# A change to a kernel

A Trainium2 kernel in raw Bass. Each change is traced through the code before it is run; then its result is given, and at the end why.

## The inputs

From the reference program:

~~~python
kernel_name = 'mk_audio_tower_d4_tok_audfeat256_r4_e63757'
~~~

The reference program's inputs, by name, type and shape:

~~~text
x: float32 [32, 256, 64]
L0_tok_w: float32 [5, 1, 64]
L0_tok_b: float32 [64]
L0_tok_gamma: float32 [64]
L0_tok_beta: float32 [64]
L0_tok_alpha: float32 [64]
L0_attn_W_alpha: float32 [64, 64]
L0_attn_W_beta: float32 [64, 64]
L0_attn_W_unary: float32 [64, 64]
L0_attn_b_unary: float32 [64]
L0_attn_W_r: float32 [64, 64]
L0_ffn_router_w: float32 [8, 64]
L0_ffn_w1: float32 [8, 64, 64]
L0_ffn_b1: float32 [8, 64]
L0_ffn_w2: float32 [8, 64, 64]
L0_ffn_b2: float32 [8, 64]
L1_attn_W: float32 [64, 64]
L1_ffn_gamma: float32 [64]
L1_ffn_beta: float32 [64]
L1_ffn_Wr: float32 [64, 8]
L1_ffn_br: float32 [8]
L1_ffn_W1: float32 [8, 64, 128]
L1_ffn_b1: float32 [8, 128]
L1_ffn_W2: float32 [8, 128, 64]
L1_ffn_b2: float32 [8, 64]
L2_attn_ln_gamma: float32 [64]
L2_attn_ln_beta: float32 [64]
L2_attn_W_qkv: float32 [768, 64]
L2_attn_W_gate: float32 [256, 64]
L2_attn_b_gate: float32 [256]
L2_attn_W_final: float32 [64, 256]
L2_attn_b_final: float32 [64]
L2_ffn_w1s: float32 [255, 64]
L2_ffn_b1s: float32 [255]
L2_ffn_w2s: float32 [255, 64, 64]
L2_ffn_b2s: float32 [255, 64]
L3_attn_Q: float32 [8, 64, 64]
L3_attn_E: float32 [8, 64, 64]
L3_ffn_Wq_pk: float32 [64, 512]
L3_ffn_pk_keys: float32 [2, 64, 8, 32]
L3_ffn_Wq: float32 [64, 512]
L3_ffn_keys_table: float32 [32768, 64]
L3_ffn_values_table: float32 [32768, 64]
L3_ffn_Wo: float32 [512, 64]
~~~

## The kernel

This version passes the check below. Parts that the changes do not touch are left out, as marked.

~~~python
from contextlib import ExitStack
import numpy as np
import concourse.bass as bass
from concourse import mybir
ALU = mybir.AluOpType
# ... lines 6 to 11 stand in the diff
GS = 4
GROUPS = SEQS // GS
TOK = GS * T
FB = F + 1
EXPERTS = 8
H2, D2 = 8, 32
NODES = 255
TREE_DEPTH = 7
PER = 8
HEADS = 8
KEYS = 64
TOPK = 16
CHUNKS = KEYS * KEYS // 128
# ... lines 25 to 30 stand in the diff
    return {
        "ident": (128, 128), "mean128": (128, 128), "off_diag": (128, 128), "upper": (128, 128),
        "causal": (128, 128),
        "tok_w": (128, TAPS * F), "tok_b": (128, F), "tok_gamma": (128, F), "tok_beta": (128, F),
        "tok_alpha": (128, F),
        "wa": (F, F), "wb": (F, F), "wu": (FB, F), "wr": (F, F),
        "m0_router": (FB, EXPERTS), "m0_w1": (FB, EXPERTS * F), "m0_w2": (128, EXPERTS * F),
# ... lines 38 to 48 left out
def lay_out(inp):
# ... lines 50 to 86 left out
    pack = np.zeros((128, sum(c for _, c in cols.values())), f)
    at = 0
    for name, (nr, nc_) in cols.items():
        assert d[name].shape == (nr, nc_), (name, d[name].shape)
        pack[:nr, at:at + nc_] = d[name]
        at += nc_
    x = np.concatenate([np.zeros((SEQS, 1, F), f), inp["x"], np.zeros((SEQS, 2, F), f)], 1)
    win = np.stack([x[:, k:k + 2 * T:2, :] for k in range(TAPS)], 2)
# ... lines 95 to 101 stand in the diff
        for p in range(2):
            head[h, p * DK:(p + 1) * DK, 64 + p * KEYS:64 + (p + 1) * KEYS] = inp["L3_ffn_pk_keys"][p, :, h, :].T
        head[h, :, 192:256] = inp["L3_ffn_Wq"][:, h * F:(h + 1) * F]
        head[h, :, 256:320] = inp["L3_ffn_Wo"][h * F:(h + 1) * F, :]
    table = np.concatenate([inp["L3_ffn_keys_table"], inp["L3_ffn_values_table"]], 1)
    table = table.reshape(HEADS, CHUNKS, 128, 2 * F).transpose(0, 2, 1, 3).reshape(HEADS, 128, CHUNKS * 2 * F)
    sel = np.zeros((2, KEYS, CHUNKS, 2, KEYS), f)
    for c in range(CHUNKS):
# ... lines 110 to 116 stand in the diff
class Memory:
    pass
def spread(ap, axis, n):
    ap = ap.unsqueeze(axis)
    shape = list(ap.shape)
    shape[axis] = n
    return ap.to_broadcast(shape)
def chain_of(eng, sem):
    count = [0]
    def link(ins):
        count[0] += 1
        ins.then_inc(sem, 1)
        eng.wait_ge(sem, count[0])
    return link
class Norm:
    def __init__(self, m, name, src, dst, turned, bank=0, eps=LN_EPS):
        self.m, self.src, self.dst, self.turned, self.bank, self.eps = m, src, dst, turned, bank, eps
        self.var, self.std = m.sem(f"{name}_var"), m.sem(f"{name}_std")
        if turned is not None:
            self.normed, self.inps, self.ready = (m.sem(f"{name}_{x}") for x in ("normed", "turned_in_psum", "turned"))
    def dve_normalize(self, v, link):
# ... lines 138 to 144 left out
        v.tensor_scalar(m.var[:], m.moments[:, :, 1], self.eps, None, ALU.add).then_inc(self.var, 1)
# ... lines 146 to 159 left out
    def act_copy(self, a):
        a.wait_ge(self.inps, 1)
        a.copy(self.turned[0:F, :], self.m.ps[0:F, self.bank, :]).then_inc(self.ready, 1)
def layer0_tokens(nc, m, g):
    loaded, parts, sums, var, std, own = (m.sem("tok_" + x) for x in (
        "window_loaded", "partial_moments", "moments_in_psum", "var", "std", "dve"))
    with nc.Block() as block:
        @block.sync
        def _(sp):
            sp.dma_start(m.window[:].rearrange("p b k -> p (b k)"), m.dram["win"][g]).then_inc(loaded, 16)
        @block.vector
        def _(v):
            link = chain_of(v, own)
            v.wait_ge(loaded, 16)
# ... lines 174 to 184 left out
            v.tensor_tensor(m.small[:, GS:2 * GS], m.small[:, GS:2 * GS], m.moments[:, :, 1], ALU.add).then_inc(parts, 1)
# ... lines 186 to 189 left out
            v.tensor_scalar(m.var[:], m.var[:], TOK_EPS, None, ALU.add).then_inc(var, 1)
# ... lines 191 to 201 left out
        def _(pe):
            pe.wait_ge(parts, 1)
            pe.matmul(m.ps[:, 0, 0:2 * GS], m.w["mean128"], m.small[:, 0:2 * GS], start=True, stop=True).then_inc(sums, 1)
        @block.scalar
        def _(a):
            a.wait_ge(var, 1)
            a.activation(m.std[:], m.var[:], ACT.Sqrt).then_inc(std, 1)
def layer0_attention(nc, m, g):
    norm = Norm(m, "l0a", m.h, m.n, m.nT)
    proj, copied, scored, masked, mixed, mixed_sb, out, own = (m.sem("l0a_" + x) for x in (
        "projected", "projections_copied", "scores", "scores_masked", "mixed", "mixed_copied", "out", "dve"))
    aT, bT = m.big[0:F, 0, :], m.big[0:F, 1, :]
    un, sT, mixT = m.big[:, 2, 0:GS * F], m.big[:, 3, :], m.big[0:F, 4, :]
    with nc.Block() as block:
        @block.tensor
        def _(pe):
# ... lines 218 to 225 left out
            for b in range(GS):
                at = slice(b * T, (b + 1) * T)
# ... lines 228 to 230 left out
            for b in range(GS):
                at = slice(b * T, (b + 1) * T)
# ... lines 233 to 239 left out
        def _(a):
            norm.act_root(a)
            norm.act_copy(a)
            a.wait_ge(proj, 1)
            a.copy(aT, m.ps[0:F, 1, :]).then_inc(copied, 1)
            a.copy(bT, m.ps[0:F, 2, :]).then_inc(copied, 1)
            a.wait_ge(mixed, 1)
            a.copy(mixT, m.ps[0:F, 5, :]).then_inc(mixed_sb, 1)
        @block.vector
        def _(v):
# ... lines 250 to 260 left out
def mixture(nc, m, which):
# ... lines 262 to 267 left out
    logits, shifted, exped, hidden, acted, out, folded, own = (m.sem(f"{name}_{x}") for x in (
# ... lines 269 to 272 left out
    with nc.Block() as block:
        @block.tensor
        def _(pe):
# ... lines 276 to 294 left out
        def _(a):
            if which:
                first.act_root(a)
            norm.act_root(a)
            norm.act_copy(a)
            a.wait_ge(shifted, 1)
            a.activation(tmp, tmp, ACT.Exp).then_inc(exped, 1)
            for u in range(units):
                a.wait_ge(hidden, u + 1)
                a.activation(act[:, u, :], m.ps[:, 2 + u % 2, :], ACT.Gelu).then_inc(acted, 1)
# ... lines 305 to 342 left out
    proj, copied, scored, maxed, exped, turned, turned_sb, out, own = (m.sem("l1a_" + x) for x in (
        "projected", "projection_copied", "scores", "max", "exp", "probs_turned", "probs_copied", "out", "dve"))
    xT, p, pT = m.big[0:F, 0, :], m.big[:, 1, :], m.big[:, 2, :]
    mx, total = m.small[:, 0:GS], m.small[:, GS:2 * GS]
    scale = F ** -0.5
# ... lines 348 to 394 left out
def layer2_attention(nc, m, g):
    norm = Norm(m, "l2a", m.h, m.n, m.nT, bank=0)
    norm2 = Norm(m, "l2a_own", m.n, m.n2, m.mT, bank=1)
    proj, copied, gated, scored, maxed, exped, vready, mixed, ogated, out, own = (m.sem("l2a_" + x) for x in (
        "projected", "projections_copied", "gate_tanh", "scores", "max", "exp", "values_scaled", "mixed", "gated",
        "out", "dve"))
    qT, kT, gT, og = m.big[:, 0:2, :], m.big[:, 2:4, :], m.big[:, 4:6, :], m.big[:, 6:8, :]
    scale = D2 ** -0.5
    pr = m.probs
    mx, total, rinv = (m.small[:, 16 * i:16 * (i + 1)] for i in range(3))
    with nc.Block() as block:
# ... lines 406 to 449 left out
        def _(a):
# ... lines 451 to 457 left out
            for pair in range(2):
                a.wait_ge(maxed, pair + 1)
                for i in range(16):
                    r, b, s = i // 4, i // 2 % 2, i % 2
                    a.activation(pr[:, pair, r, b, s, :], m.ps[:, 4 * pair + r, (i % 4) * T:(i % 4 + 1) * T], ACT.Exp,
                                 bias=m.l2max[:, pair, i:i + 1], scale=scale,
                                 accum_out=m.l2sum[:, pair, i:i + 1]).then_inc(exped, 1)
        @block.vector
        def _(v):
# ... lines 467 to 485 left out
            for pair in range(2):
                v.wait_ge(exped, 16 * (pair + 1))
                link(v.reciprocal(rinv, m.l2sum[:, pair, :]))
                for b in range(2):
                    vals = m.values[:, 2 * pair + b, :].rearrange("p (s r d) -> p s r d", s=2, r=4)
# ... lines 491 to 499 left out
def layer2_tree(nc, m, g):
    norm = Norm(m, "l2t", m.h, m.n, m.nT)
    scored, absed, acted, product, weighted, summed, own = (m.sem("l2t_" + x) for x in (
        "scores", "abs", "gelu", "products", "weighted", "summed", "dve"))
    right, ind, gate = m.tree[:, 0], m.tree[:, 1], m.tree[:, 2]
    scores = m.ps[:, 0:2, :].rearrange("p k (b n) -> p (k b) n", b=2)
    steps = [(b, c) for b in range(GS) for c in range((NODES + 1) // PER // 2)]
    with nc.Block() as block:
        @block.tensor
        def _(pe):
# ... lines 510 to 515 left out
            for i, (b, c) in enumerate(steps):
                if i >= 3:
                    pe.wait_ge(weighted, i - 2)
                for k in range(2):
                    n = min(PER, NODES - (2 * c + k) * PER) * F
                    at = (2 * c + k) * PER * F
# ... lines 522 to 525 left out
        def _(a):
            norm.act_root(a)
            norm.act_copy(a)
            a.wait_ge(scored, 1)
            a.activation(gate, scores, ACT.Abs).then_inc(absed, 1)
            a.wait_ge(absed, 1)
            a.activation(gate, gate, ACT.Gelu).then_inc(acted, 1)
        @block.vector
        def _(v):
# ... lines 535 to 546 left out
            for i, (b, c) in enumerate(steps):
# ... lines 548 to 551 left out
                v.tensor_tensor(m.weighted[:, i % 3, 0:n, :],
                                m.ps[:, 2 + 2 * (i % 3):4 + 2 * (i % 3), :].rearrange("p k (n f) -> p (k n) f", f=F)[:, 0:n, :],
                                spread(gate[:, b, 2 * c * PER:2 * c * PER + n], 2, F), ALU.mult).then_inc(weighted, 1)
# ... lines 555 to 560 left out
        def _(pool):
            for i, (b, c) in enumerate(steps):
                n = min(2 * PER, NODES - 2 * c * PER)
                pool.wait_ge(weighted, i + 1)
                if c:
                    pool.wait_ge(summed, i)
                    pool.tensor_tensor(m.summed[:, b, 0:n, :], m.summed[:, b, 0:n, :], m.weighted[:, i % 3, 0:n, :],
                                       ALU.add).then_inc(summed, 1)
                else:
                    pool.tensor_copy(m.summed[:, b], m.weighted[:, i % 3]).then_inc(summed, 1)
def layer3_attention(nc, m, g):
    norm = Norm(m, "l3a", m.h, m.n, m.nT)
    proj, copied, evals, ecopied, omega, masked, out, own = (m.sem("l3a_" + x) for x in (
        "queries", "queries_copied", "values", "values_copied", "omega", "omega_masked", "out", "dve"))
    qT = m.big
    with nc.Block() as block:
        @block.tensor
        def _(pe):
# ... lines 579 to 584 left out
            pe.wait_ge(copied, HEADS)
            for b in range(GS):
                nb = m.nT[0:F, b * T:(b + 1) * T]
                if b >= 1:
                    pe.wait_ge(ecopied, b)
                pe.matmul(m.ps[:, 3, :], nb, m.w["a3_e"], start=True, stop=True).then_inc(evals, 1)
                for half in range(2):
                    i = 2 * b + half
                    if i >= 2:
                        pe.wait_ge(masked, i - 1)
# ... lines 595 to 597 left out
                for half in range(2):
                    pe.wait_ge(masked, 2 * b + half + 1)
# ... lines 600 to 605 left out
        def _(a):
            norm.act_root(a)
            norm.act_copy(a)
            for h in range(HEADS):
                a.wait_ge(proj, h + 1)
                a.copy(qT[0:F, h, :], m.ps[0:F, 1 + h % 2, :]).then_inc(copied, 1)
            for b in range(GS):
                a.wait_ge(evals, b + 1)
                if b >= 2:
                    a.wait_ge(out, b - 1)
                a.copy(m.evals[:, b % 2, :], m.ps[:, 3, :]).then_inc(ecopied, 1)
        @block.vector
        def _(v):
            link = chain_of(v, own)
            norm.dve_normalize(v, link).then_inc(norm.normed, 1)
            for b in range(GS):
                for half in range(2):
                    v.wait_ge(omega, 2 * b + half + 1)
                    if b >= 1:
                        v.wait_ge(out, b)
                    v.tensor_tensor(m.omega[:, half, :].rearrange("p (k t) -> p k t", t=T),
                                    m.ps[:, 4 + half, :].rearrange("p (k t) -> p k t", t=T),
                                    spread(m.w["upper"], 1, 4), ALU.mult).then_inc(masked, 1)
            v.wait_ge(out, GS)
            link(v.tensor_tensor(m.h[:], m.h[:], m.ps[:, 6, 0:GS * F].rearrange("p (b f) -> p b f", b=GS), ALU.add))
def layer3_input(nc, m, g):
    norm = Norm(m, "l3i", m.h, m.n, m.nT)
    own, kept = m.sem("l3i_dve"), m.sem("l3i_kept")
    with nc.Block() as block:
        @block.tensor
        def _(pe):
            norm.pe_turn(pe)
        @block.scalar
        def _(a):
            norm.act_root(a)
            a.wait_ge(norm.inps, 1)
            a.copy(m.nT_all[:, bass.ts(g, TOK)], m.ps[0:F, 0, :]).then_inc(kept, 1)
            a.wait_ge(kept, 1)
        @block.vector
        def _(v):
            link = chain_of(v, own)
            norm.dve_normalize(v, link).then_inc(norm.normed, 1)
# ... lines 648 to 824 stand in the diff
        sems = {}
        def sem(name):
# ... lines 827 to 838 stand in the diff
        m.h_all = sb(ctx, "h_all", [128, SEQS * F])
        m.nT_all = sb(ctx, "nT_all", [F, SEQS * T])
        m.big = sb(ctx, "big", [128, 8, TOK])
        cols = pack_columns()
        m.packed = sb(ctx, "packed", [128, sum(c for _, c in cols.values())])
        m.w, at = {}, 0
        for name, (nr, n) in cols.items():
            m.w[name] = m.packed[0:nr, at:at + n]
            at += n
        with ExitStack() as phase:
# ... lines 849 to 863 left out
            m.values = sb(phase, "values", [128, GS, H2 * D2])
# ... lines 865 to 874 left out
            loaded = sem("weights_loaded")
            with nc.Block() as block:
                @block.sync
                def _(sp):
                    sp.dma_start(m.packed[:], pack).then_inc(loaded, 16)
                    sp.dma_start(m.tree_w2[:], tree_w2).then_inc(loaded, 16)
                    sp.wait_ge(loaded, 32)
                @block.vector
                def _(v):
                    v.memset(m.nT[F:FB, :], 1.0)
                    v.memset(m.mT[F:FB, :], 1.0)
                    v.memset(m.ones[:], 1.0)
            with nc.Fori(0, groups) as g:
                for layer in layers:
                    layer(nc, m, g)
                layer3_input(nc, m, g)
                nc.all_engine_barrier(sems_to_clear=used())
# ... lines 892 to 914 stand in the diff
                m.outw = sb(phase, "outw", [128, GS, F])
                loaded = sem("selectors_loaded")
                with nc.Block() as block:
                    @block.sync
# ... lines 919 to 929 stand in the diff
            def _(sp):
                n = groups * GS
                sp.dma_start(out[0:n].rearrange("b t f -> t b f"), m.h_all[:, 0:n * F].rearrange("t (b f) -> t b f", f=F)).then_inc(stored, 16)
                sp.wait_ge(stored, 16)
def kernel(**inputs):
    import concourse.bacc as bacc
# ... lines 936 to 942 stand in the diff
    return r.results[0]["out_dram"]
~~~

## The check

Each version is built for the chip and then run in the instruction-level simulator with its race detector on. The run must end, and the outputs must be finite and agree with the reference within bounds. A version can fail by a data race, a semaphore race, a deadlock, NaN or inf, wrong values, a read of memory that it has not written, or a refusal by the build. The simulator fills memory that was never written with NaN and refuses most reads of bytes that still belong to an earlier tile.

## Change 1, to the kernel above

~~~diff
--- before.py
+++ after.py
@@ -6,6 +6,7 @@
 ACT = mybir.ActivationFunctionType
 AX = mybir.AxisListType
 F32 = mybir.dt.float32
+F16 = mybir.dt.float16
 SEQS, T_IN, F = 32, 256, 64
 T = T_IN // 2
 TAPS = 5
@@ -25,6 +26,10 @@
 DK = 32
 BANKS = 8
 LOWEST = -3.0e38
+PIECE = 8
+SHIFT = 40.0
+EXP_ZERO = -87.3
+SCORE_MIN = -30000.0
 LN_EPS = 1e-5
 TOK_EPS = 1e-3
 def pack_columns():
@@ -95,7 +100,7 @@
     win = win.reshape(GROUPS, GS, T, TAPS * F).transpose(0, 2, 1, 3)
     tree_w2 = np.concatenate([inp["L2_ffn_w2s"].transpose(1, 0, 2).reshape(F, -1),
                               inp["L2_ffn_b2s"].reshape(1, -1)], 0)
-    head = np.zeros((HEADS, F, 320), f)
+    head = np.zeros((HEADS + 1, F, 320), f)
     wq_pk = inp["L3_ffn_Wq_pk"].reshape(F, 2, HEADS, DK)
     for h in range(HEADS):
         head[h, :, 0:64] = wq_pk[:, :, h, :].reshape(F, 64)
@@ -110,7 +115,7 @@
         for j in range(2):
             sel[0, :, c, j, :] = np.eye(KEYS)
             sel[1, 2 * c + j, c, j, :] = 1
-    sel = sel.reshape(128, CHUNKS * 128)
+    sel = sel.reshape(128, CHUNKS * 128).astype(np.float16)
     arrays = {"pack": pack, "win": win.reshape(GROUPS, T, GS * TAPS * F), "tree_w2": tree_w2, "head": head,
               "table": table, "sel": sel}
     return {k: np.ascontiguousarray(v) for k, v in arrays.items()}
@@ -648,177 +653,425 @@
             link(v.tensor_copy(m.h_all[:, bass.ts(g, GS * F)], m.h[:].rearrange("p b f -> p (b f)")))
 LAYERS = [layer0_tokens, layer0_attention, layer0_mixture, layer1_attention, layer1_mixture,
           layer2_attention, layer2_tree, layer3_attention]
-def load_head(nc, m, h):
-    loaded = m.sem("head_loaded")
+def stairs():
+    return [(0, 1, 16), (1, 1, 8), (2, 2, 5), (4, 4, 3), (8, 8, 1)]
+class Memory3:
+    NAMES = ("weights_loaded", "input", "query_in_psum", "query", "attn_query", "scores_in_psum", "scores", "best16",
+             "exp16", "factor", "scores_shifted", "scores_turned", "factor_spread", "high", "low", "factor_copied",
+             "sum", "exp", "weights", "product", "kv", "kv_turned", "values", "masked", "attn_max", "attn_exp",
+             "probs_turned", "probs_copied", "mixed", "mixed_copied", "out", "out_added", "dve", "output_weights")
+    def __init__(self, m, groups, heads):
+        self.m, self.groups, self.heads = m, groups, heads
+        self.s = {n: m.sem("pk_" + n) for n in self.NAMES}
+        self.links = 0
+    def pe_queries(self, pe, k):
+        m, s = self.m, self.s
+        pe.wait_ge(s["weights_loaded"], 16 * k)
+        pe.wait_ge(s["input"], k)
+        if k > 1 or m.backs:
+            pe.wait_ge(s["values"], k)
+            pe.wait_ge(s["masked"], k)
+        pe.matmul(m.ps[0:F, 6, :], m.front[:, 0:64], m.x[:], start=True, stop=True)
+        pe.matmul(m.ps[0:F, 7, :], m.front[:, 192:256], m.x[:], start=True, stop=True).then_inc(s["query_in_psum"], 1)
+    def pe_scores(self, pe, k):
+        m, s = self.m, self.s
+        pe.wait_ge(s["query"], k)
+        for b in range(GS):
+            last = pe.matmul(m.ps[:, 6, b * 128:(b + 1) * 128], m.qT[:, b * T:(b + 1) * T], m.front[:, 64:192],
+                             start=True, stop=True)
+        last.then_inc(s["scores_in_psum"], 1)
+    def pe_turn_scores(self, pe, k):
+        m, s = self.m, self.s
+        pe.wait_ge(s["scores_shifted"], k)
+        for b in range(GS):
+            at = slice(b * T, (b + 1) * T)
+            last = pe.transpose(m.ps[:, 6, at], m.sc[:, at], m.w["ident"])
+        last.then_inc(s["scores_turned"], 1)
+        pe.wait_ge(s["factor"], k)
+        if m.backs:
+            pe.wait_ge(s["out_added"], k)
+        else:
+            pe.wait_ge(s["attn_query"], k)
+        for b in range(GS):
+            at = slice(b * T, (b + 1) * T)
+            last = pe.matmul(m.ps[:, 7, at], m.factor[:, b:b + 1].to_broadcast([128, 128]), m.w["ident"],
+                             start=True, stop=True)
+        last.then_inc(s["factor_spread"], 1)
+    def pe_sum(self, pe, u, c):
+        m, s = self.m, self.s
+        n = u * CHUNKS + c
+        if n >= 4:
+            pe.wait_ge(s["weights"], n - 3)
+        if u == 1 and c == 0:
+            pe.wait_ge(s["high"], 1)
+            pe.wait_ge(s["low"], 1)
+        sel = m.sel[:, c * 128:(c + 1) * 128]
+        pe.matmul(m.ps[:, c % 4, :], sel, m.high[:, u, :], start=True, stop=False)
+        pe.matmul(m.ps[:, c % 4, :], sel, m.low[:, u, :], start=False, stop=True).then_inc(s["sum"], 1)
+    def pe_product(self, pe, u, c):
+        m, s = self.m, self.s
+        if u == 0 and c % PIECE == 0:
+            loaded = m.table_loaded[c // PIECE]
+            pe.wait_ge(loaded, 16)
+            pe.sem_clear(loaded)
+        pe.wait_ge(s["weights"], u * CHUNKS + c + 1)
+        if u == 1 and c == 0:
+            pe.wait_ge(s["kv"], 1)
+        pe.matmul(m.ps[:, 4 + u, :], m.table[:, c * 128:(c + 1) * 128], m.wts[:, (u * CHUNKS + c) % 3, :],
+                  start=c == 0, stop=c == CHUNKS - 1).then_inc(s["product"], 1)
+    def pe_attention_scores(self, pe, k, q):
+        m, s = self.m, self.s
+        pe.wait_ge(s["kv"], k)
+        if k > 1:
+            pe.wait_ge(s["high"], k - 1)
+            pe.wait_ge(s["low"], k - 1)
+            pe.wait_ge(s["factor_copied"], k - 1)
+        for b in range(GS):
+            at = slice(b * T, (b + 1) * T)
+            pe.transpose(m.ps[:, 6, at], m.kvT[:, at], m.w["ident"])
+            last = pe.matmul(m.ps[:, 7, at], m.aT[:, q, at], m.kvT[0:F, at], start=True, stop=True)
+        last.then_inc(s["kv_turned"], 1)
+    def pe_turn_probs(self, pe, k):
+        m, s = self.m, self.s
+        pe.wait_ge(s["attn_exp"], GS * k)
+        if m.fronts:
+            pe.wait_ge(s["attn_query"], k)
+        for b in range(GS):
+            at = slice(b * T, (b + 1) * T)
+            last = pe.transpose(m.ps[:, 7, at], m.probs3[:, at], m.w["ident"])
+        last.then_inc(s["probs_turned"], 1)
+    def pe_mix(self, pe, k):
+        m, s = self.m, self.s
+        pe.wait_ge(s["probs_copied"], k)
+        for b in range(GS):
+            at = slice(b * T, (b + 1) * T)
+            last = pe.matmul(m.ps[0:F, 7, at], m.vals[:, b, :], m.probsT[:, at], start=True, stop=True)
+        last.then_inc(s["mixed"], 1)
+    def pe_out(self, pe, k, q):
+        m, s = self.m, self.s
+        pe.wait_ge(s["mixed_copied"], k)
+        for b in range(GS):
+            last = pe.matmul(m.ps[:, 7, b * F:(b + 1) * F], m.mixT[:, b * T:(b + 1) * T], m.wo[:, q, :],
+                             start=True, stop=True)
+        last.then_inc(s["out"], 1)
+    def act_input(self, a, k, group):
+        m, s = self.m, self.s
+        if k > 1:
+            a.wait_ge(s["query_in_psum"], k - 1)
+        a.copy(m.x[:], m.nT_all[:, bass.ts(group, TOK)]).then_inc(s["input"], 1)
+    def act_queries(self, a, k, q):
+        m, s = self.m, self.s
+        a.wait_ge(s["query_in_psum"], k)
+        a.copy(m.qT[:], m.ps[0:F, 6, :]).then_inc(s["query"], 1)
+        a.copy(m.aT[:, q, :], m.ps[0:F, 7, :]).then_inc(s["attn_query"], 1)
+    def act_scores(self, a, k):
+        m, s = self.m, self.s
+        a.wait_ge(s["scores_in_psum"], k)
+        a.copy(m.sc[:], m.ps[:, 6, :]).then_inc(s["scores"], 1)
+    def act_exp16(self, a, k):
+        m, s = self.m, self.s
+        a.wait_ge(s["best16"], k)
+        a.activation(m.e16[:], m.v16[:], ACT.Exp)
+        a.activation(m.efloor[:], m.floor[:], ACT.Exp, bias=m.shift[:, 1:2]).then_inc(s["exp16"], 1)
+    def act_high(self, a, k, q):
+        m, s = self.m, self.s
+        a.wait_ge(s["scores_turned"], k)
+        a.copy(m.high[:, q, :], m.ps[:, 6, :]).then_inc(s["high"], 1)
+    def act_exp(self, a, u, c):
+        m, s = self.m, self.s
+        n = u * CHUNKS + c
+        a.wait_ge(s["sum"], n + 1)
+        if n >= 3:
+            a.wait_ge(s["weights"], n - 2)
+        a.activation(m.exps[:, n % 3, :], m.ps[:, c % 4, :], ACT.Exp, bias=m.shift[:, 0:1]).then_inc(s["exp"], 1)
+    def act_attention(self, a, k):
+        m, s = self.m, self.s
+        a.wait_ge(s["attn_max"], k)
+        for b in range(GS):
+            at = slice(b * T, (b + 1) * T)
+            a.activation(m.probs3[:, at], m.msk[:, at], ACT.Exp, bias=m.amax[:, b:b + 1], scale=F ** -0.5,
+                         accum_out=m.asum[:, b:b + 1]).then_inc(s["attn_exp"], 1)
+    def act_probs(self, a, k):
+        m, s = self.m, self.s
+        a.wait_ge(s["probs_turned"], k)
+        a.copy(m.probsT[:], m.ps[:, 7, :]).then_inc(s["probs_copied"], 1)
+    def act_mixed(self, a, k):
+        m, s = self.m, self.s
+        a.wait_ge(s["mixed"], k)
+        a.copy(m.mixT[:], m.ps[0:F, 7, :]).then_inc(s["mixed_copied"], 1)
+    def link(self, v, ins):
+        self.links += 1
+        ins.then_inc(self.s["dve"], 1)
+        v.wait_ge(self.s["dve"], self.links)
+    def dve_weights(self, v, u, c):
+        m, s = self.m, self.s
+        n = u * CHUNKS + c
+        v.wait_ge(s["exp"], n + 1)
+        if n >= 3:
+            v.wait_ge(s["product"], n - 2)
+        v.scalar_tensor_tensor(m.wts[:, n % 3, :], m.ps[:, c % 4, :], 0.0, m.exps[:, n % 3, :], ALU.is_ge,
+                               ALU.mult).then_inc(s["weights"], 1)
+    def scores_by_half(self):
+        return self.m.sc[:].rearrange("p (i k) -> p i k", k=KEYS)
+    def dve_first8(self, v, k, half):
+        m, s = self.m, self.s
+        v.wait_ge(s["scores"], k)
+        for i in range(half * GS, (half + 1) * GS):
+            last = v.max(m.top[:, i, 0:8], self.scores_by_half()[:, i, :])
+        self.link(v, last)
+    def dve_strike8(self, v, half):
+        m = self.m
+        for i in range(half * GS, (half + 1) * GS):
+            last = v.match_replace(out=m.rest[:, i, :], in_to_replace=m.top[:, i, 0:8],
+                                   in_values=self.scores_by_half()[:, i, :], imm_value=LOWEST)
+        self.link(v, last)
+    def dve_second8(self, v, half):
+        m = self.m
+        for i in range(half * GS, (half + 1) * GS):
+            last = v.max(m.top[:, i, 8:16], m.rest[:, i, :])
+        self.link(v, last)
+    def dve_candidates(self, v):
+        m = self.m
+        self.link(v, v.tensor_tensor(m.topd[:], m.top[:], m.top[:, :, 0:1].to_broadcast([128, 2 * GS, TOPK]), ALU.subtract))
+        pairs = m.topd[:].rearrange("p (b s) r -> p b s r", s=2)
+        at = 0
+        for a0, na, nb in stairs():
+            last = v.tensor_tensor(m.cand[:, :, at:at + na * nb].rearrange("p b (x y) -> p b x y", x=na),
+                                   spread(pairs[:, :, 0, a0:a0 + na], 3, nb), spread(pairs[:, :, 1, 0:nb], 2, na), ALU.add)
+            at += na * nb
+        self.link(v, last)
+    def dve_best16(self, v, part):
+        m = self.m
+        for b in range(GS):
+            if part == 0:
+                last = v.max(m.v16[:, b, 0:8], m.cand[:, b, :])
+            elif part == 1:
+                last = v.match_replace(out=m.cand2[:, b, :], in_to_replace=m.v16[:, b, 0:8], in_values=m.cand[:, b, :],
+                                       imm_value=LOWEST)
+            else:
+                last = v.max(m.v16[:, b, 8:16], m.cand2[:, b, :])
+        self.link(v, last)
+    def dve_floor(self, v, k):
+        m, s = self.m, self.s
+        self.link(v, v.tensor_scalar(m.floor[:], m.v16[:, :, TOPK - 1], 1.0 + 2.0 ** -19, -2.0 ** -22, ALU.mult, ALU.add))
+        v.tensor_scalar(m.floor[:], m.floor[:], EXP_ZERO, None, ALU.max).then_inc(s["best16"], 1)
+        v.wait_ge(s["best16"], k)
+    def dve_shift_scores(self, v, k):
+        m, s = self.m, self.s
+        byhalf = self.scores_by_half()
+        self.link(v, v.tensor_tensor(byhalf, byhalf, m.top[:, :, 0:1].to_broadcast([128, 2 * GS, KEYS]), ALU.subtract))
+        second = m.sc[:].rearrange("p (b s k) -> p b s k", s=2, k=KEYS)[:, :, 1, :]
+        self.link(v, v.tensor_tensor(second, second, spread(m.floor[:], 2, KEYS), ALU.subtract))
+        v.tensor_scalar(m.sc[:], m.sc[:], SCORE_MIN, None, ALU.max).then_inc(s["scores_shifted"], 1)
+    def dve_factor(self, v, k):
+        m, s = self.m, self.s
+        v.wait_ge(s["exp16"], k)
+        self.link(v, v.tensor_reduce(m.sum16[:], m.e16[:], AX.X, ALU.add))
+        self.link(v, v.reciprocal(m.sum16[:], m.sum16[:]))
+        v.tensor_tensor(m.factor[:], m.sum16[:], m.efloor[:], ALU.mult).then_inc(s["factor"], 1)
+    def dve_low(self, v, k, q):
+        m, s = self.m, self.s
+        v.wait_ge(s["high"], k)
+        v.tensor_tensor(m.low[:, q, :], m.ps[:, 6, :], m.high[:, q, :], ALU.subtract).then_inc(s["low"], 1)
+    def dve_factor_copy(self, v, k, q):
+        m, s = self.m, self.s
+        v.wait_ge(s["factor_spread"], k)
+        v.tensor_copy(m.factorT[:, q, :], m.ps[:, 7, :]).then_inc(s["factor_copied"], 1)
+    def dve_kv(self, v, k, q):
+        m, s = self.m, self.s
+        if k > 1:
+            v.wait_ge(s["product"], CHUNKS * (k - 1))
+        v.tensor_tensor(m.kvT[:], m.ps[:, 4 + q, :], m.factorT[:, q, :], ALU.mult).then_inc(s["kv"], 1)
+    def dve_values(self, v, k):
+        m, s = self.m, self.s
+        v.wait_ge(s["kv_turned"], k)
+        v.tensor_copy(m.vals[:], m.ps[:, 6, :].rearrange("p (b c) -> p b c", b=GS)[:, :, F:2 * F]).then_inc(s["values"], 1)
+        v.tensor_tensor(m.msk[:].rearrange("p (b t) -> p b t", b=GS), m.ps[:, 7, :].rearrange("p (b t) -> p b t", b=GS),
+                        spread(m.w["causal"], 1, GS), ALU.add).then_inc(s["masked"], 1)
+    def dve_attention_max(self, v, k):
+        m, s = self.m, self.s
+        v.wait_ge(s["masked"], k)
+        self.link(v, v.tensor_reduce(m.amax[:], m.msk[:].rearrange("p (b t) -> p b t", b=GS), AX.X, ALU.max))
+        v.tensor_scalar(m.amax[:], m.amax[:], -F ** -0.5, None, ALU.mult).then_inc(s["attn_max"], 1)
+    def dve_out(self, v, k, group):
+        m, s = self.m, self.s
+        v.wait_ge(s["attn_exp"], GS * k)
+        self.link(v, v.reciprocal(m.arec[:], m.asum[:]))
+        v.wait_ge(s["out"], k)
+        v.tensor_tensor(m.outw[:], m.ps[:, 7, 0:GS * F].rearrange("p (b f) -> p b f", b=GS),
+                        spread(m.arec[:], 2, F), ALU.mult).then_inc(s["out_added"], 1)
+        v.wait_ge(s["out_added"], k)
+        state = m.h_all[:, bass.ts(group, GS * F)]
+        self.link(v, v.tensor_tensor(state, state, m.outw[:].rearrange("p b f -> p (b f)"), ALU.add))
+def first_front(nc, m, lay):
+    m.fronts, m.backs = True, False
+    lay.links = 0
+    s = lay.s
     with nc.Block() as block:
         @block.sync
         def _(sp):
-            sp.dma_start(m.table[:], m.dram["table"][h]).then_inc(loaded, 16)
-            sp.dma_start(m.head[:], m.dram["head"][h]).then_inc(loaded, 16)
-            sp.wait_ge(loaded, 32)
-def stairs():
-    return [(0, 1, 16), (1, 1, 8), (2, 2, 5), (4, 4, 3), (8, 8, 1)]
-def memory_and_attention(nc, m, g):
-    names = ("input", "query_in_psum", "query", "scores_in_psum", "scores", "best", "threshold", "exp16", "limits",
-             "scores_turned", "scores_copied", "spread_in_psum", "sum", "exp", "weights", "table_product", "kv",
-             "kv_turned", "values", "attn_scores", "attn_max", "attn_exp", "probs_turned", "probs_copied", "mixed",
-             "mixed_copied", "out")
-    s = {n: m.sem("pk_" + n) for n in names}
-    own = m.sem("pk_dve")
-    wq_pk, keys, wq, wo = m.head[:, 0:64], m.head[:, 64:192], m.head[:, 192:256], m.head[:, 256:320]
-    x, qT, aT = m.big[0:F, 0, :], m.big[0:F, 1, :], m.big[0:F, 2, :]
-    sc, scT, kvT = m.big[:, 3, :], m.big[:, 4, :], m.big[:, 5, :]
-    probs, probsT, mixT = m.big[:, 6, :], m.big[:, 7, :], m.big[0:F, 3, :]
-    floor, rinv = m.floor[:, 0, :], m.floor[:, 1, :]
-    cand = m.cand
-    scb = sc.rearrange("p (b s k) -> p b s k", b=GS, s=2)
-    v16, top = m.v16, m.top
-    scale = F ** -0.5
-    with nc.Block() as block:
+            sp.dma_start(m.front[:], m.dram["head"][0, :, 0:256]).then_inc(s["weights_loaded"], 16)
+            sp.wait_ge(s["weights_loaded"], 16)
+            for i in range(CHUNKS // PIECE):
+                at = slice(i * PIECE * 128, (i + 1) * PIECE * 128)
+                sp.dma_start(m.table[:, at], m.dram["table"][0, :, at]).then_inc(m.table_loaded[i], 16)
         @block.tensor
         def _(pe):
-            pe.wait_ge(s["input"], 1)
-            pe.matmul(m.ps[0:F, 0, :], wq_pk, x, start=True, stop=True)
-            pe.matmul(m.ps[0:F, 1, :], wq, x, start=True, stop=True).then_inc(s["query_in_psum"], 1)
-            pe.wait_ge(s["query"], 2)
-            for b in range(GS):
-                last = pe.matmul(m.ps[:, 2, b * 128:(b + 1) * 128], qT[:, b * T:(b + 1) * T], keys, start=True, stop=True)
-            last.then_inc(s["scores_in_psum"], 1)
-            pe.wait_ge(s["limits"], 1)
-            for b in range(GS):
-                at = slice(b * T, (b + 1) * T)
-                last = pe.transpose(m.ps[:, 3, at], sc[:, at], m.w["ident"])
-            last.then_inc(s["scores_turned"], 1)
-            for b in range(GS):
-                at = slice(b * T, (b + 1) * T)
-                for i in range(2):
-                    last = pe.matmul(m.ps[:, i, at], m.limit[:, i, b:b + 1].to_broadcast([128, 128]), m.w["ident"],
-                                     start=True, stop=True)
-            last.then_inc(s["spread_in_psum"], 1)
-            pe.wait_ge(s["scores_copied"], 3)
-            for c in range(CHUNKS + 2):
-                if c < CHUNKS:
-                    if c >= 4:
-                        pe.wait_ge(s["weights"], c - 3)
-                    pe.matmul(m.ps[:, 4 + c % 4, :], m.sel[:, c * 128:(c + 1) * 128], scT, start=True, stop=True).then_inc(s["sum"], 1)
-                if c >= 2:
-                    k = c - 2
-                    pe.wait_ge(s["weights"], k + 1)
-                    pe.matmul(m.ps[:, 2, :], m.table[:, k * 128:(k + 1) * 128], m.wts[:, k % 3, :], start=k == 0,
-                              stop=k == CHUNKS - 1).then_inc(s["table_product"], 1)
-            pe.wait_ge(s["kv"], 1)
-            for b in range(GS):
-                at = slice(b * T, (b + 1) * T)
-                pe.transpose(m.ps[:, 0, at], kvT[:, at], m.w["ident"])
-                last = pe.matmul(m.ps[:, 1, at], aT[:, at], kvT[0:F, at], start=True, stop=True)
-            last.then_inc(s["attn_scores"], 1)
-            for b in range(GS):
-                at = slice(b * T, (b + 1) * T)
-                pe.wait_ge(s["attn_exp"], b + 1)
-                last = pe.transpose(m.ps[:, 3, at], probs[:, at], m.w["ident"])
-            last.then_inc(s["probs_turned"], 1)
-            pe.wait_ge(s["probs_copied"], 1)
-            pe.wait_ge(s["values"], 1)
-            for b in range(GS):
-                at = slice(b * T, (b + 1) * T)
-                last = pe.matmul(m.ps[0:F, 4, at], m.vals[:, b, :], probsT[:, at], start=True, stop=True)
-            last.then_inc(s["mixed"], 1)
-            pe.wait_ge(s["mixed_copied"], 1)
-            for b in range(GS):
-                last = pe.matmul(m.ps[:, 5, b * F:(b + 1) * F], mixT[:, b * T:(b + 1) * T], wo, start=True, stop=True)
-            last.then_inc(s["out"], 1)
+            lay.pe_queries(pe, 1)
+            lay.pe_scores(pe, 1)
+            lay.pe_turn_scores(pe, 1)
         @block.scalar
         def _(a):
-            a.copy(x, m.nT_all[:, bass.ts(g, TOK)]).then_inc(s["input"], 1)
-            a.wait_ge(s["query_in_psum"], 1)
-            a.copy(qT, m.ps[0:F, 0, :]).then_inc(s["query"], 1)
-            a.copy(aT, m.ps[0:F, 1, :]).then_inc(s["query"], 1)
-            a.wait_ge(s["scores_in_psum"], 1)
-            a.copy(sc, m.ps[:, 2, :]).then_inc(s["scores"], 1)
-            a.wait_ge(s["threshold"], 1)
-            a.activation(m.e16[:], m.d16[:], ACT.Exp).then_inc(s["exp16"], 1)
-            a.wait_ge(s["scores_turned"], 1)
-            a.copy(scT, m.ps[:, 3, :]).then_inc(s["scores_copied"], 1)
-            for c in range(CHUNKS):
-                a.wait_ge(s["sum"], c + 1)
-                if c >= 3:
-                    a.wait_ge(s["weights"], c - 2)
-                a.activation(m.exps[:, c % 3, :], m.ps[:, 4 + c % 4, :], ACT.Exp).then_inc(s["exp"], 1)
-            a.wait_ge(s["attn_max"], 1)
-            for b in range(GS):
-                at = slice(b * T, (b + 1) * T)
-                a.activation(probs[:, at], m.msk[:, at], ACT.Exp, bias=m.amax[:, b:b + 1], scale=scale,
-                             accum_out=m.asum[:, b:b + 1]).then_inc(s["attn_exp"], 1)
-            a.wait_ge(s["probs_turned"], 1)
-            a.copy(probsT, m.ps[:, 3, :]).then_inc(s["probs_copied"], 1)
-            a.wait_ge(s["mixed"], 1)
-            a.copy(mixT, m.ps[0:F, 4, :]).then_inc(s["mixed_copied"], 1)
+            lay.act_input(a, 1, 0)
+            lay.act_queries(a, 1, 0)
+            lay.act_scores(a, 1)
+            lay.act_exp16(a, 1)
+            lay.act_high(a, 1, 0)
         @block.vector
         def _(v):
-            link = chain_of(v, own)
-            v.wait_ge(s["scores"], 1)
-            for i in range(2 * GS):
-                last = v.max(top[:, i, 0:8], scb[:, i // 2, i % 2, :])
-            link(last)
-            for i in range(2 * GS):
-                last = v.match_replace(out=m.rest[:, i, :], in_to_replace=top[:, i, 0:8], in_values=scb[:, i // 2, i % 2, :],
-                                       imm_value=LOWEST)
-            link(last)
-            for i in range(2 * GS):
-                last = v.max(top[:, i, 8:16], m.rest[:, i, :])
-            link(last)
-            at = 0
-            for a0, na, nb in stairs():
-                for b in range(GS):
-                    last = v.tensor_tensor(cand[:, b, at:at + na * nb].rearrange("p (x y) -> p x y", x=na),
-                                           spread(top[:, 2 * b, a0:a0 + na], 2, nb),
-                                           spread(top[:, 2 * b + 1, 0:nb], 1, na), ALU.add)
-                at += na * nb
-            link(last)
-            for b in range(GS):
-                last = v.max(v16[:, b, 0:8], cand[:, b, :])
-            link(last)
-            for b in range(GS):
-                last = v.match_replace(out=m.cand2[:, b, :], in_to_replace=v16[:, b, 0:8], in_values=cand[:, b, :],
-                                       imm_value=LOWEST)
-            link(last)
-            for b in range(GS):
-                last = v.max(v16[:, b, 8:16], m.cand2[:, b, :])
-            link(last)
-            v.tensor_tensor(m.d16[:], v16[:], v16[:, :, 0:1].to_broadcast([128, GS, TOPK]), ALU.subtract).then_inc(s["threshold"], 1)
-            v.wait_ge(s["threshold"], 1)
-            link(v.tensor_tensor(scb[:, :, 1, :], scb[:, :, 1, :], v16[:, :, 0:1].to_broadcast([128, GS, KEYS]), ALU.subtract))
-            link(v.scalar_tensor_tensor(m.mag[:], top[:, :, 0], -1.0, top[:, :, 0], ALU.mult, ALU.max))
-            link(v.tensor_reduce(m.mag2[:], m.mag[:].rearrange("p (b s) -> p b s", s=2), AX.X, ALU.add))
-            link(v.scalar_tensor_tensor(m.limit[:, 0, :], m.mag2[:], -2.0 ** -20, m.d16[:, :, TOPK - 1], ALU.mult, ALU.add))
-            v.wait_ge(s["exp16"], 1)
-            link(v.tensor_reduce(m.mag2[:], m.e16[:], AX.X, ALU.add))
-            v.reciprocal(m.limit[:, 1, :], m.mag2[:]).then_inc(s["limits"], 1)
-            v.wait_ge(s["spread_in_psum"], 1)
-            v.tensor_copy(floor, m.ps[:, 0, :]).then_inc(s["scores_copied"], 1)
-            v.tensor_copy(rinv, m.ps[:, 1, :]).then_inc(s["scores_copied"], 1)
-            v.wait_ge(s["scores_copied"], 3)
-            for c in range(CHUNKS):
-                v.wait_ge(s["exp"], c + 1)
-                if c >= 3:
-                    v.wait_ge(s["table_product"], c - 2)
-                link(v.tensor_tensor(m.wts[:, c % 3, :], m.ps[:, 4 + c % 4, :], floor, ALU.is_ge))
-                v.tensor_tensor(m.wts[:, c % 3, :], m.wts[:, c % 3, :], m.exps[:, c % 3, :], ALU.mult).then_inc(s["weights"], 1)
-            v.wait_ge(s["table_product"], CHUNKS)
-            v.tensor_tensor(kvT, m.ps[:, 2, :], rinv, ALU.mult).then_inc(s["kv"], 1)
-            v.wait_ge(s["attn_scores"], 1)
-            v.tensor_copy(m.vals[:], m.ps[:, 0, :].rearrange("p (b c) -> p b c", b=GS)[:, :, F:2 * F]).then_inc(s["values"], 1)
-            link(v.tensor_tensor(m.msk[:].rearrange("p (b t) -> p b t", b=GS), m.ps[:, 1, :].rearrange("p (b t) -> p b t", b=GS),
-                                 spread(m.w["causal"], 1, GS), ALU.add))
-            link(v.tensor_reduce(m.amax[:], m.msk[:].rearrange("p (b t) -> p b t", b=GS), AX.X, ALU.max))
-            v.tensor_scalar(m.amax[:], m.amax[:], -scale, None, ALU.mult).then_inc(s["attn_max"], 1)
-            v.wait_ge(s["attn_exp"], GS)
-            link(v.reciprocal(m.arec[:], m.asum[:]))
-            v.wait_ge(s["out"], 1)
-            link(v.tensor_tensor(m.outw[:], m.ps[:, 5, 0:GS * F].rearrange("p (b f) -> p b f", b=GS),
-                                 spread(m.arec[:], 2, F), ALU.mult))
-            state = m.h_all[:, bass.ts(g, GS * F)]
-            link(v.tensor_tensor(state, state, m.outw[:].rearrange("p b f -> p (b f)"), ALU.add))
+            v.memset(m.ps[:, 5, :], 0.0)
+            v.memset(m.factorT[:, 1, :], 0.0)
+            v.memset(m.aT[:, 1, :], 0.0)
+            v.memset(m.wo[:, 1, :], 0.0)
+            for half in range(2):
+                lay.dve_first8(v, 1, half)
+                lay.dve_strike8(v, half)
+                lay.dve_second8(v, half)
+            lay.dve_candidates(v)
+            for part in range(3):
+                lay.dve_best16(v, part)
+            lay.dve_floor(v, 1)
+            lay.dve_shift_scores(v, 1)
+            lay.dve_factor(v, 1)
+            lay.dve_low(v, 1, 0)
+            lay.dve_factor_copy(v, 1, 0)
+def two_units(nc, m, lay, j):
+    m.fronts, m.backs = True, True
+    lay.links = 0
+    s = lay.s
+    groups, heads = lay.groups, lay.heads
+    with nc.Block() as block:
+        @block.sync
+        def _(sp):
+            for u in range(2):
+                k = u + 1
+                if k > 1:
+                    sp.wait_ge(s["scores_in_psum"], k - 1)
+                sp.dma_start(m.front[:], m.dram["head"][(j * 2 + (u + 1)) // groups, :, 0:256]).then_inc(s["weights_loaded"], 16)
+                sp.dma_start(m.wo[:, u, :], m.dram["head"][(j * 2 + u) // groups, :, 256:320]).then_inc(s["output_weights"], 16)
+            for i in range(CHUNKS // PIECE):
+                at = slice(i * PIECE * 128, (i + 1) * PIECE * 128)
+                sp.wait_ge(s["product"], CHUNKS + (i + 1) * PIECE)
+                sp.dma_start(m.table[:, at], m.dram["table"][(j * 2 + 2) // groups % heads, :, at]).then_inc(m.table_loaded[i], 16)
+            sp.wait_ge(s["output_weights"], 32)
+        @block.tensor
+        def _(pe):
+            for u in range(2):
+                k = u + 1
+                for c in range(CHUNKS):
+                    lay.pe_sum(pe, u, c)
+                    if c >= 2:
+                        lay.pe_product(pe, u, c - 2)
+                    elif u == 1:
+                        lay.pe_product(pe, 0, CHUNKS - 2 + c)
+                    if c == 4:
+                        lay.pe_attention_scores(pe, k, 1 - u)
+                    if c == 7:
+                        lay.pe_queries(pe, k)
+                    if c == 10:
+                        lay.pe_scores(pe, k)
+                    if c == 12:
+                        lay.pe_turn_probs(pe, k)
+                    if c == 15:
+                        lay.pe_mix(pe, k)
+                    if c == 18:
+                        lay.pe_out(pe, k, 1 - u)
+                    if c == 27:
+                        lay.pe_turn_scores(pe, k)
+            for c in range(CHUNKS - 2, CHUNKS):
+                lay.pe_product(pe, 1, c)
+        @block.scalar
+        def _(a):
+            for u in range(2):
+                k = u + 1
+                for c in range(CHUNKS):
+                    lay.act_exp(a, u, c)
+                    if c == 0:
+                        lay.act_input(a, k, (j * 2 + (u + 1)) % groups)
+                    if c == 8:
+                        lay.act_queries(a, k, 1 - u)
+                    if c == 9:
+                        lay.act_attention(a, k)
+                    if c == 11:
+                        lay.act_scores(a, k)
+                    if c == 13:
+                        lay.act_probs(a, k)
+                    if c == 16:
+                        lay.act_mixed(a, k)
+                    if c == 24:
+                        lay.act_exp16(a, k)
+                    if c == 28:
+                        lay.act_high(a, k, 1 - u)
+        @block.vector
+        def _(v):
+            for u in range(2):
+                k = u + 1
+                for c in range(CHUNKS):
+                    lay.dve_weights(v, u, c)
+                    if c == 2:
+                        lay.dve_kv(v, k, 1 - u)
+                    if c == 5:
+                        lay.dve_values(v, k)
+                    if c == 6:
+                        lay.dve_attention_max(v, k)
+                    if c in (12, 13):
+                        lay.dve_first8(v, k, c - 12)
+                    if c in (14, 15):
+                        lay.dve_strike8(v, c - 14)
+                    if c in (16, 17):
+                        lay.dve_second8(v, c - 16)
+                    if c == 18:
+                        lay.dve_candidates(v)
+                    if c == 19:
+                        lay.dve_out(v, k, (j * 2 + (u + groups - 1)) % groups)
+                    if c in (20, 21, 22):
+                        lay.dve_best16(v, c - 20)
+                    if c == 23:
+                        lay.dve_floor(v, k)
+                    if c == 24:
+                        lay.dve_shift_scores(v, k)
+                    if c == 25:
+                        lay.dve_factor(v, k)
+                    if c == 29:
+                        lay.dve_low(v, k, 1 - u)
+                    if c == 30:
+                        lay.dve_factor_copy(v, k, 1 - u)
+def last_back(nc, m, lay):
+    m.fronts, m.backs = False, True
+    lay.links = 0
+    with nc.Block() as block:
+        @block.sync
+        def _(sp):
+            for loaded in m.table_loaded:
+                sp.wait_ge(loaded, 16)
+        @block.tensor
+        def _(pe):
+            lay.pe_attention_scores(pe, 1, 1)
+            lay.pe_turn_probs(pe, 1)
+            pe.wait_ge(lay.s["values"], 1)
+            lay.pe_mix(pe, 1)
+            lay.pe_out(pe, 1, 1)
+        @block.scalar
+        def _(a):
+            lay.act_attention(a, 1)
+            lay.act_probs(a, 1)
+            lay.act_mixed(a, 1)
+        @block.vector
+        def _(v):
+            lay.dve_kv(v, 1, 1)
+            lay.dve_values(v, 1)
+            lay.dve_attention_max(v, 1)
+            lay.dve_out(v, 1, lay.groups - 1)
 def audio_tower(nc, win, pack, tree_w2, head, table, sel, out, layers=LAYERS, last=True, groups=GROUPS, heads=HEADS):
     with ExitStack() as ctx:
         m = Memory()
@@ -827,12 +1080,13 @@
             if name not in sems:
                 sems[name] = ctx.enter_context(nc.semaphore(name))
             return sems[name]
-        def sb(where, name, shape):
-            return where.enter_context(nc.sbuf_tensor(name, shape, F32))
+        def sb(where, name, shape, dtype=F32):
+            return where.enter_context(nc.sbuf_tensor(name, shape, dtype))
         def used():
             nums = [x.num for x in sems.values()]
             assert max(nums) - min(nums) + 1 == len(nums)
             return range(min(nums), max(nums) + 1)
+        m.table_loaded = [ctx.enter_context(nc.semaphore(f"table_piece_{i}_loaded")) for i in range(CHUNKS // PIECE)]
         m.sem = sem
         m.dram = {"win": win, "table": table, "head": head}
         m.ps = ctx.enter_context(nc.psum_tensor("ps", [128, BANKS, 512], F32))
@@ -892,23 +1146,36 @@
         if last:
             with ExitStack() as phase:
                 m.table = sb(phase, "table", [128, CHUNKS * 2 * F])
-                m.head = sb(phase, "head", [F, 320])
-                m.sel = sb(phase, "sel", [128, CHUNKS * 128])
+                m.front = sb(phase, "front", [F, 256])
+                m.wo = sb(phase, "wo", [F, 2, F])
+                m.sel = sb(phase, "sel", [128, CHUNKS * 128], F16)
+                m.x = sb(phase, "x", [F, TOK])
+                m.qT = sb(phase, "qT", [F, TOK])
+                m.aT = sb(phase, "aT", [F, 2, TOK])
+                m.sc = sb(phase, "sc", [128, TOK])
                 m.top = sb(phase, "top", [128, 2 * GS, TOPK])
+                m.topd = sb(phase, "topd", [128, 2 * GS, TOPK])
                 m.rest = sb(phase, "rest", [128, 2 * GS, KEYS])
                 m.cand = sb(phase, "cand", [128, GS, 54])
                 m.cand2 = sb(phase, "cand2", [128, GS, 54])
                 m.v16 = sb(phase, "v16", [128, GS, TOPK])
-                m.d16 = sb(phase, "d16", [128, GS, TOPK])
                 m.e16 = sb(phase, "e16", [128, GS, TOPK])
-                m.mag = sb(phase, "mag", [128, 2 * GS])
-                m.mag2 = sb(phase, "mag2", [128, GS])
-                m.limit = sb(phase, "limit", [128, 2, GS])
-                m.floor = sb(phase, "floor", [128, 2, TOK])
+                m.floor = sb(phase, "floor", [128, GS])
+                m.efloor = sb(phase, "efloor", [128, GS])
+                m.sum16 = sb(phase, "sum16", [128, GS])
+                m.factor = sb(phase, "factor", [128, GS])
+                m.factorT = sb(phase, "factorT", [128, 2, TOK])
+                m.high = sb(phase, "high", [128, 2, TOK], F16)
+                m.low = sb(phase, "low", [128, 2, TOK], F16)
+                m.shift = sb(phase, "shift", [128, 2])
                 m.exps = sb(phase, "exps", [128, 3, TOK])
                 m.wts = sb(phase, "wts", [128, 3, TOK])
+                m.kvT = sb(phase, "kvT", [128, TOK])
                 m.vals = sb(phase, "vals", [128, GS, F])
                 m.msk = sb(phase, "msk", [128, TOK])
+                m.probs3 = sb(phase, "probs3", [128, TOK])
+                m.probsT = sb(phase, "probsT", [128, TOK])
+                m.mixT = sb(phase, "mixT", [F, TOK])
                 m.amax = sb(phase, "amax", [128, GS])
                 m.asum = sb(phase, "asum", [128, GS])
                 m.arec = sb(phase, "arec", [128, GS])
@@ -919,11 +1186,17 @@
                     def _(sp):
                         sp.dma_start(m.sel[:], sel).then_inc(loaded, 16)
                         sp.wait_ge(loaded, 16)
-                with nc.Fori(0, heads) as h:
-                    load_head(nc, m, h)
-                    with nc.Fori(0, groups) as g:
-                        memory_and_attention(nc, m, g)
-                        nc.all_engine_barrier(sems_to_clear=used())
+                    @block.vector
+                    def _(v):
+                        v.memset(m.shift[:, 0:1], -SHIFT)
+                        v.memset(m.shift[:, 1:2], SHIFT)
+                lay = Memory3(m, groups, heads)
+                first_front(nc, m, lay)
+                nc.all_engine_barrier(sems_to_clear=used())
+                with nc.Fori(0, heads * groups // 2) as j:
+                    two_units(nc, m, lay, j)
+                    nc.all_engine_barrier(sems_to_clear=used())
+                last_back(nc, m, lay)
         stored = sem("stored")
         with nc.Block() as block:
             @block.sync
@@ -936,7 +1209,7 @@
     from concourse.bass_utils import run_bass_kernel_spmd
     arrays = lay_out({k: np.asarray(v) for k, v in inputs.items()})
     nc = bacc.Bacc("TRN2", target_bir_lowering=False, num_devices=1)
-    args = {k: nc.dram_tensor(k + "_dram", a.shape, F32, kind="ExternalInput").ap() for k, a in arrays.items()}
+    args = {k: nc.dram_tensor(k + "_dram", a.shape, mybir.dt.from_np(a.dtype), kind="ExternalInput").ap() for k, a in arrays.items()}
     out = nc.dram_tensor("out_dram", (SEQS, T, F), F32, kind="ExternalOutput").ap()
     audio_tower(nc, **args, out=out)
     r = run_bass_kernel_spmd(nc, [{k + "_dram": a for k, a in arrays.items()}], core_ids=[0])
~~~

### Trace

1. The hunks in order.
   - Constants F16, PIECE=8, SHIFT=40, EXP_ZERO, SCORE_MIN.
   - `head` gains a ninth, zero entry; `sel` becomes float16.
   - `load_head` and `memory_and_attention` go. `Memory3`, `first_front`, `two_units` and `last_back` come: a pipeline over unit pairs, PSUM banks 0-3 sums, 4/5 products, 6/7 the rest.
   - `sb` takes a dtype; four `table_loaded` semaphores are made outside `sems`.
   - New SBUF tiles; `m.shift` memsets; new driver loop; DRAM dtypes from arrays.

2. Loop indices. CHUNKS = 64*64/128 = 32, groups = 8, heads = 8, so j runs 0..31. For u=1, j=31: head index (62+2)//8 = 8, which the ninth entry covers. The table index (64//8)%8 = 0 is in range. `wo` index at u=1 is 63//8 = 7. In j=3, units 6 and 7 use head 0, and the reload takes (8)//8 = 1. The back at u=0 belongs to unit 2j-1, but `wo[:,0]` is loaded from (2j)//groups. Which slot does it read?

3. `pe_out(pe, k, 1 - u)`: u=0 reads slot 1, loaded in the previous trip at u=1 with index of unit 2j-1. u=1 reads slot 0, loaded this trip at u=0 for unit 2j. Indices agree. But the load of slot 0 in this trip against `pe_out` at u=1: does a wait order them? `pe_out` waits only `mixed_copied`; nothing on `tensor` waits `output_weights`. The only wait is SP's `sp.wait_ge(s["output_weights"], 32)` at the end of its block.

4. Trace whether another path orders the u=0 `wo` DMA before PE's u=1 read. SP issues front(u=0) with `weights_loaded`, then wo slot 0, then waits `scores_in_psum` ≥1, then front(u=1), and wo slot 1. PE at u=1, c=7 waits `weights_loaded` ≥32, which covers both front DMAs, not the wo one. The Trainium skill's DMA page states that completion is not FIFO per issuing engine, and that the ordering an author has is the completion semaphore. So PE's read of `m.wo[:, 0, :]` at u=1, c=18 has no wait on that DMA. SP's product waits come later: `product` ≥ 32+8 = 40 waits on PE, the wrong direction. PE does wait on `table_loaded` only at u=0. So that read is unordered with the write of slot 0.

5. The other slot: wo slot 1 is written by SP at u=1, after `scores_in_psum` ≥1. Its earlier reader is `pe_out` at u=0, c=18. `pe_scores` for k=1 is at c=10, before c=18. So the DMA into slot 1, issued once scores arrive at c=10, can overwrite slot 1 while `pe_out(pe,1,1)` at c=18 of u=0 still needs unit 2j-1's weights. The waits on SP's second trip: only `scores_in_psum` ≥ 1. Nothing holds it until `out`. The write is for unit 2j+1, the read for unit 2j-1. Within a head the bytes are equal, and across heads they differ. For j=4: u=0 back is unit 7 (head 0), and slot 1 is overwritten with head 1. For j=0 slot 1 holds zeros and the back is of kvT = 0 times zero factor.

6. Is this overwrite certain or schedule-dependent? The DMA needs about 2 µs by the skill's DMA page, while c=10 to c=18 is eight chunks, each several 512-column matmuls; the DMA likely lands first. Either way it is unordered, which a race detector reports in the first trip j=0: the `wo[:,1]` read at c=18 and the write after `scores_in_psum`.

7. Do other accesses fault sooner? In `first_front`: `v.memset(m.ps[:, 5, :])` is read by `dve_kv` in the next block, past an all-engine barrier. The front DMA is waited on by `pe_queries`: `weights_loaded` ≥16. `input` ≥1 comes from ACT. Since `backs` is False, the values waits are skipped at k=1. Bank 7 is overwritten by factor spread after `attn_query`≥1: closed. Bank 6 is overwritten by `pe_scores` after `query`, and by the transposes after `scores_shifted`, which follows `scores` through `dve_first8`: closed.

8. `act_exp16` writes `m.e16` without increment, then `m.efloor` with `exp16`. DVE reads `e16` after `exp16`. Engine-attached updates fire on completion and ScalarE is strict FIFO, so this closes in the same shape as DVE's `last` link. `e16` sums exp of negatives; `efloor` = exp(floor+40), floor ≥ -87.3: finite. Weight: the sum minus floor has exp(sum-40); the selected maximum is ≤47.3, finite.

9. `high` bank-6 access: ACT copies bank 6, DVE `dve_low` waits `high`; serial. In the main loop `high[:,1]` is written at u=0, c=28, with its prior readers, the u=1 sums of the last trip among them, behind the barrier. At u=1 `high[:,0]` is written after the u=0 sums: ACT's `act_exp` at n≥32 has seen those sums. Closed.

10. Bank 7 in u=0: attention scores at c=4 wait `kv`; `masked` read precedes `pe_queries`; queries are copied at `attn_query`, before probs; `pe_mix` overwrites after `probs_copied`; `pe_out` after `mixed_copied`; factor spread after `out_added`. Closed. The table reload waits product ≥40 for piece 0, and PE's next trip clears `table_loaded`, with the waited values at 16 and a barrier between. The DMA increment may arrive across the barrier, but only one is outstanding per semaphore. `wts` with mod-3 slots waits `product` n-2: closed.

11. Deadlock check: PE at u=0, c=4 waits `kv` 1, which DVE gives after weights at c=2, fed by sums 0..2: met. At c=27 it waits `scores_shifted`, from DVE after c=24's weights, which need sum 24: met; `factor` after c=25 needs `exp16`, given by ACT after c=24: met. At c=7 `values` follows DVE weights of c=5: met.

12. Weighing: the new queries, bank-6/7 hand-offs and the table pieces close. The `wo` DMAs do not: slot 1 is overwritten from `scores_in_psum` of c=10 while PE reads it at c=18, and slot 0's load is waited for by SP alone. The unordered pair already occurs in trip j=0, before any wrong value could be compared. The forecast is a data race on `m.wo`, with wrong outputs at head changes as the lesser alternative.

Verdict before the run: it fails with a data race (chance of passing: 5 in 100).

### Result

The version failed with a data race.

~~~text
RaceCondition: Single-core race (core 0)
READ(wo) without proper synchronization with prior op WRITE(wo) that updates pk_output_weights to 32, but this READ only waited on pk_output_weights >= 0. The prior op is SDMA packets on HWDGE queue of SP (qSPDynamicHW) engines 0,1,2,3,4,5,6,7,8,9,10,11,12,13,14,15 (#19 on engine 0).
Prior Instruction I-2075 :  SP DMACopy out=[dt.float32@wo_set+64:[[128, 64], [1, 64]], R64[SP_bcreg0_lo:SP_bcreg0_hi]] in=[dt.float32@head_dram_set:R[SP_tmp_2073][[320, 64], [1, 64]], R64[SP_bcreg0_lo:SP_bcreg0_hi]] queue=qSPDynamicHW mode=Copy oob_is_err=True cce_op=AluOpType.bypass single_packet=False ant_dge_precooked=False  update:S[pk_output_weights]+=16
Current Instruction I-2230 :  PE Matmult wait:S[pk_mixed_copied]>=1 out=[dt.float32@ps_set+3584:[[4096, 128], [1, 64]]] in=[dt.float32@wo_set+64:[[128, 64], [1, 64]], dt.float32@mixT_set:[[512, 64], [1, 128]]] start_tensor_calc=True stop_tensor_calc=True tile_size=(64, 128) tile_position=(0, 0) 
~~~

## Trying a fix

Step 5 found it: I-2075 fills slot 1 (`wo_set+64`), bringing `pk_output_weights` to 32, while I-2230, `pe_out` at u=0 behind `pk_mixed_copied` 1, still reads that slot. Step 4's unwaited slot 0 load needs its own wait, placed before `out` so both loads can share the semaphore.

~~~diff
--- before.py
+++ after.py
@@ -959,4 +959,6 @@
                     sp.wait_ge(s["scores_in_psum"], k - 1)
                 sp.dma_start(m.front[:], m.dram["head"][(j * 2 + (u + 1)) // groups, :, 0:256]).then_inc(s["weights_loaded"], 16)
+                if k > 1:
+                    sp.wait_ge(s["out"], k - 1)
                 sp.dma_start(m.wo[:, u, :], m.dram["head"][(j * 2 + u) // groups, :, 256:320]).then_inc(s["output_weights"], 16)
             for i in range(CHUNKS // PIECE):
@@ -986,4 +988,6 @@
                         lay.pe_mix(pe, k)
                     if c == 18:
+                        if u == 0:
+                            pe.wait_ge(s["output_weights"], 16)
                         lay.pe_out(pe, k, 1 - u)
                     if c == 27:
~~~

The slot 1 load now follows `out` 1, so it follows the slot's reader. PE's wait for 16 precedes that `out`, so the second load's increments come after the wait and cannot fill its count. No cycle arises: SP issues the slot 0 load and the second `front` load before waiting for `out`. `last_back` gets no new wait. The remaining risk is a hidden race or a numeric miss in the fp16 threshold. Chance of passing: 86 in 100.

The patched version passed the check.

The run confirms that the check accepts the patched version; it was not run on a chip. `sp.wait_ge(s["out"], k - 1)` cures the slot 1 fault. The PE wait for 16 adds more order than needed: "Step 4's unwaited slot 0 load needs its own wait" is false, since `weights_loaded` 32 already covers that load. With the patch, the second `wo` load is issued only after `out` 1 of chunk 18. This new wait does not hold back the first table reload, because that reload waits for `product` 40, which PE reaches after `out` 1.

## Why change 1 failed

A buffer may be reloaded only after its last reader; the rule comes from the message and the code. Before the change, `load_head` filled `m.head` once per head and SP waited for it, ahead of the group loop that read it. After the change, SP's closing wait and the barrier protect only the next trip's read, not the read inside the trip. A chip could be harmed (not run): at j=4 the read needs unit 7's head 0, while the DMA brings unit 9's head 1.

The trace in hindsight. Steps 5 and 6 decided it.

Step 4 is false in "not the wo one" and in "So that read is unordered with the write of slot 0", and step 12 repeats it with "slot 0's load is waited for by SP alone". PE waits `weights_loaded` >= 32 at u=1, c=7. The second front DMA is issued after slot 0's load, and both have 64 partitions, so each runs on 16 engines. By the strongly ordered increment on the Trainium skill's DMA page, each engine's increment lands after its earlier writes, so 32 covers slot 0. The page's warning that completion is not FIFO applies where the later DMA runs on fewer engines than the earlier one.

The patched version adds a PE wait for slot 0, so its pass does not test this point.

To carry over. When a double-buffered weight slot is reloaded by DMA in a pipelined loop, check that the wait before the reload follows the slot's last reader, here `pe_out`, and not an earlier stage such as `pe_scores`.
